# A change to a kernel

A Trainium2 kernel in raw Bass. Each change is traced through the code before it is run; then its result is given, and at the end why.

## The inputs

The reference program's inputs, by name, type and shape:

~~~text
r_dense_features: float32 [2048, 128]
ids: int32 [2048, 26]
tbl_0: float32 [1250, 128]
tbl_1: float32 [12500, 128]
tbl_2: float32 [1250, 128]
tbl_3: float32 [1250, 128]
tbl_4: float32 [125000, 128]
tbl_5: float32 [1250, 128]
tbl_6: float32 [1000, 128]
tbl_7: float32 [1000, 128]
tbl_8: float32 [1250, 128]
tbl_9: float32 [1000, 128]
tbl_10: float32 [12500, 128]
tbl_11: float32 [12500, 128]
tbl_12: float32 [1000, 128]
tbl_13: float32 [1250, 128]
tbl_14: float32 [1000, 128]
tbl_15: float32 [1000, 128]
tbl_16: float32 [1250, 128]
tbl_17: float32 [1000, 128]
tbl_18: float32 [1000, 128]
tbl_19: float32 [1250, 128]
tbl_20: float32 [1000, 128]
tbl_21: float32 [1000, 128]
tbl_22: float32 [12500, 128]
tbl_23: float32 [1250, 128]
tbl_24: float32 [12500, 128]
tbl_25: float32 [12500, 128]
W_top1: float32 [479, 512]
b_top1: float32 [512]
W_top2: float32 [512, 256]
b_top2: float32 [256]
W_top3: float32 [256, 1]
~~~

## The kernel

This version passes the check below.

~~~python
import concourse.bass as bass
from concourse import mybir
from contextlib import ExitStack
BATCH = 2048
DIM = 128
TABLE_ROWS = [1250, 12500, 1250, 1250, 125000, 1250, 1000, 1000, 1250, 1000, 12500, 12500, 1000,
              1250, 1000, 1000, 1250, 1000, 1000, 1250, 1000, 1000, 12500, 1250, 12500, 12500]
N_TABLES = len(TABLE_ROWS)
FEATURES = N_TABLES + 1
HIDDEN1 = 512
HIDDEN2 = 256
TILE = 128
N_TILES = BATCH // TILE
SLOTS = 2
GROUPS = N_TILES // SLOTS
GCOLS = SLOTS * TILE
LAST = GROUPS - 1
N_ONEHOT = 9
SMALL = min(TABLE_ROWS)
ONEHOT_TABLES = [f for f in range(N_TABLES) if TABLE_ROWS[f] == SMALL][:N_ONEHOT]
GATHERED_TABLES = [f for f in range(N_TABLES) if f not in ONEHOT_TABLES]
N_GATHERED = len(GATHERED_TABLES)
TABLE_ORDER = GATHERED_TABLES + ONEHOT_TABLES
SPLIT = N_GATHERED + 1
OH_ROWS = 8
OH_PARTS = SMALL // OH_ROWS
OH_HALVES = 1
HALF_ROWS = OH_ROWS // OH_HALVES
HALVES = N_ONEHOT * OH_HALVES
ONEHOT_BUFS = 3
EARLY_TABLES = 3
LOAD_PARTS = 112
PER_BANK = 512 // TILE
BATCH_SIZES = [min(PER_BANK, N_GATHERED - i) for i in range(0, N_GATHERED, PER_BANK)]
T_BATCHES = len(BATCH_SIZES)
EMB_SLOTS = 8
PACK = 4
GMM = TILE // PACK
CHUNK = 8
CHUNKS = GMM // CHUNK
PAIR_G = FEATURES - 1
GRAM_M = PACK * PAIR_G
ROWS = 32
LAST_M = (PACK - 1) * ROWS + PAIR_G
PER_GRAM = CHUNK * 128 // GCOLS
COPIES = -(-N_ONEHOT // 2)
BLOCK = 3
PAIR_KT = 3
BLOCKS = [(0, 0, 0), (12, 0, 78), (24, 0, 120),
          (3, 1, 0), (15, 1, 69), (18, 1, 102),
          (6, 2, 0), (9, 2, 60), (21, 2, 111)]
KT_BLOCKS = [[m for m in BLOCKS if m[1] == kt] for kt in range(PAIR_KT)]
BLOCKS.sort()
KT_ROWS = [127, 126, 126, 128]
BIAS_ROW = 126
KT1 = PAIR_KT + 1
M1 = HIDDEN1 // 128
M2 = HIDDEN2 // 128
N_MOVES = len(BLOCKS)
STORES = [(0, 12), (12, PAIR_G - 12)]
N_STORES = PACK * len(STORES)
def block_size(f):
    return min(BLOCK, PAIR_G - f), PAIR_G - f
def pair_row(f, g):
    place = [0] + [t + 1 for t in TABLE_ORDER]
    i, j = sorted((place[f], place[g + 1]))
    return i * (2 * FEATURES - i - 1) // 2 + j - i - 1
def batch_slot(n):
    slot = n % EMB_SLOTS
    return slot, sum(BATCH_SIZES[k % T_BATCHES] for k in range(slot, n + 1, EMB_SLOTS))
def bank_uses(bank, n):
    return len(range(bank, n, 2))
def batches_after(i):
    return [k for k in range(T_BATCHES) if max(0, N_ONEHOT - 1 - T_BATCHES + k) == i]
def build(nc, dense_t, ids, ids_t, tables, w1, w2, b2, w3, scratch, out):
    fp32 = mybir.dt.float32
    fp32r = mybir.dt.float32r
    i32 = mybir.dt.int32
    ALU = mybir.AluOpType
    ACT = mybir.ActivationFunctionType
    ids_v = ids.rearrange("(p t) f -> p (t f)", t=N_TILES)
    out_v = out.rearrange("(p t) o -> p (t o)", t=N_TILES)
    ctx = ExitStack()
    with ctx:
        def sb(name, shape, dt=fp32):
            return ctx.enter_context(nc.sbuf_tensor(name, shape, dt))
        def pb(name, shape):
            return ctx.enter_context(nc.psum_tensor(name, shape, fp32))
        def sem(name):
            return ctx.enter_context(nc.semaphore(name))
        def over(name, shape):
            with nc.sbuf_tensor(name + "_raw", shape, fp32) as raw:
                pass
            return raw, sb(name + "_low", shape, fp32r)
        def under(name, shape):
            return ctx2.enter_context(nc.sbuf_tensor(name, shape, fp32))
        ids_all = sb("ids_all", [128, N_TILES, N_GATHERED], i32)
        with nc.sbuf_tensor("ids_by_table", [128, GCOLS], i32) as ids_by_table:
            pass
        ids_cast = sb("ids_cast", [128, GCOLS], fp32r)
        emb = sb("emb", [128, EMB_SLOTS, PER_BANK, DIM])
        featT = sb("featT", [128, SLOTS * GMM, FEATURES, PACK])
        gram_all = sb("gram", [GRAM_M, PACK * PAIR_G * GMM])
        gram = gram_all[:, :].rearrange("p (j g k) -> p j g k", j=PACK, g=PAIR_G)
        last_gram = gram_all[0:PAIR_G, :].rearrange("f (g s) -> f g s", g=PAIR_G)
        with ExitStack() as ctx2:
            w1_last = under("w1_last", [128, KT1, HIDDEN1])
            w2_last = under("w2_last", [128, M1, HIDDEN2])
            h1_last = under("h1_last", [128, M1, GCOLS])
            feat_last = under("feat_last", [128, TILE, ROWS])
        table_high = sb("table_high", [OH_PARTS, N_ONEHOT, OH_ROWS * DIM], fp32r)
        table_raw, table_low = over("table", [OH_PARTS, N_ONEHOT, OH_ROWS * DIM])
        row_id_int = sb("row_id_int", [128, OH_ROWS], i32)
        row_id = sb("row_id", [128, OH_ROWS])
        x1 = sb("x1", [128, KT1, GCOLS])
        x1_high = sb("x1_high", [128, KT1, GCOLS], fp32r)
        x1_low = sb("x1_low", [128, KT1, GCOLS], fp32r)
        h1_high = sb("h1_high", [128, M1, GCOLS], fp32r)
        h1_low = sb("h1_low", [128, M1, GCOLS], fp32r)
        h2 = sb("h2", [128, M2, GCOLS])
        y = sb("y", [128, N_TILES])
        w1_high = sb("w1_high", [128, KT1, HIDDEN1], fp32r)
        w1_raw, w1_low = over("w1", [128, KT1, HIDDEN1])
        w2_high = sb("w2_high", [128, M1, HIDDEN2], fp32r)
        w2_raw, w2_low = over("w2", [128, M1, HIDDEN2])
        w3_sb = sb("w3_sb", [128, M2])
        b2_sb = sb("b2_sb", [128, M2])
        ident = sb("ident", [128, 128])
        ident_r = sb("ident_r", [128, 128], fp32r)
        onehot = sb("onehot", [128, ONEHOT_BUFS, HALF_ROWS, GCOLS], fp32r)
        ps_t = [pb(f"ps_t{i}", [128, PER_BANK * TILE]) for i in range(2)]
        ps_g = [pb(f"ps_g{i}", [128, CHUNK, 128]) for i in range(2)]
        ps_m = [pb(f"ps_m{i}", [128, 512]) for i in range(2)]
        ps_y = ps_m[1][:, 0:SLOTS]
        ids_loaded = sem("ids_loaded")
        ids_by_table_loaded = sem("ids_by_table_loaded")
        gathered = [sem(f"gathered{i}") for i in range(EMB_SLOTS)]
        dense_loaded = sem("dense_loaded")
        dense_copied = sem("dense_copied")
        dense_high = sem("dense_high")
        dense_low = sem("dense_low")
        vectors_loaded = sem("vectors_loaded")
        ident_ready = sem("ident_ready")
        row_ids_made = sem("row_ids_made")
        row_ids_cast = sem("row_ids_cast")
        setup_done = sem("setup_done")
        ids_casted = sem("ids_casted")
        table_loaded = [sem(f"table_loaded{i}") for i in range(N_ONEHOT)]
        table_high_made = sem("table_high_made")
        table_low_made = sem("table_low_made")
        table_in_bank = [sem(f"table_in_bank{h}") for h in range(2)]
        weights_loaded = [sem(f"weights_loaded{i}") for i in range(2)]
        weights_high_made = sem("weights_high_made")
        weights_low_made = sem("weights_low_made")
        ids_spread = sem("ids_spread")
        onehot_made = sem("onehot_made")
        onehot_used = sem("onehot_used")
        products_copied = sem("products_copied")
        transposed = sem("transposed")
        bank_copied = [sem(f"bank_copied{i}") for i in range(2)]
        gram_made = sem("gram_made")
        gram_copied = sem("gram_copied")
        last_gram_copied = [sem(f"last_gram_copied{i}") for i in range(2)]
        last_features_made = sem("last_features_made")
        gram_stored = [sem(f"gram_stored{b}") for b in range(SLOTS)]
        x1_packed = sem("x1_packed")
        x1_high_made = sem("x1_high_made")
        x1_low_made = sem("x1_low_made")
        h1_made = sem("h1_made")
        h1_high_made = sem("h1_high_made")
        h1_low_made = sem("h1_low_made")
        h2_made = sem("h2_made")
        h2_copied = sem("h2_copied")
        y_made = sem("y_made")
        y_copied = sem("y_copied")
        last_weights_loaded = sem("last_weights_loaded")
        last_x1_packed = [sem(f"last_x1_packed{kt}") for kt in range(PAIR_KT)]
        last_h1_made = sem("last_h1_made")
        last_h1_even = sem("last_h1_even")
        last_h1_odd = sem("last_h1_odd")
        last_h2_made = sem("last_h2_made")
        last_h2_even = sem("last_h2_even")
        last_h2_odd = sem("last_h2_odd")
        out_stored = sem("out_stored")
        def features(f, n, b=None):
            packs = slice(0, SLOTS * GMM) if b is None else slice(b * GMM, (b + 1) * GMM)
            return featT[:, packs, f:f + n, :].rearrange("d m f j -> d f m j")
        def last_features(f, n):
            return feat_last[:, :, f:f + n].rearrange("d s f -> d f s")
        def onehot_rows(q, i, n):
            at = i % PER_GRAM * GCOLS
            buffer = ps_g[0 if q == 0 else i // PER_GRAM % 2]
            return buffer[:, :, :].rearrange("p k n -> p (k n)")[:, at:at + n * GCOLS]
        def transposed_batch(q, b, i):
            n = (SLOTS * q + b) * T_BATCHES + i
            k = BATCH_SIZES[i]
            src = ps_t[n % 2][:, 0:k * TILE]
            if (q, b) == (LAST, 1):
                return last_features(1 + i * PER_BANK, k), src.rearrange("d (f s) -> d f s", f=k)
            return features(1 + i * PER_BANK, k, b), src.rearrange("d (f m j) -> d f m j", f=k, j=PACK)
        def tile_cols(b):
            return slice(b * TILE, (b + 1) * TILE)
        def gram_copy(b, c):
            n = b * CHUNKS + c
            src = ps_g[n % 2][0:GRAM_M, :, 0:GRAM_M].rearrange("p k (g j) -> p j g k", j=PACK)
            return gram[:, :, :, c * CHUNK:(c + 1) * CHUNK], src
        def last_gram_copy(c, s):
            at = s * GMM + c * CHUNK
            src = ps_g[c % 2][s * ROWS:s * ROWS + PAIR_G, :, s * PAIR_G:(s + 1) * PAIR_G]
            return last_gram[:, :, at:at + CHUNK], src.rearrange("f k g -> f g k")
        def last_block(f, kt, row):
            n, g = block_size(f)
            return x1[row:row + n * g, kt, tile_cols(1)], last_gram[f:f + n, f:PAIR_G, :]
        def h_bank(m):
            return ps_m[m % 2][:, 0:GCOLS]
        last_h1_banks = [ps[:, 0:TILE] for ps in ps_m + ps_t]
        last_h2_banks = [ps_g[1][:, m * CHUNK // 2, :] for m in range(M2)]
        last_y = ps_g[0][:, 0, 0:SLOTS]
        table_banks = [ps_g[1][0:OH_PARTS, h * CHUNK // 2:(h + 1) * CHUNK // 2, :].rearrange("p k n -> p (k n)")
                       for h in range(2)]
        table_halves = [slice(h * PER_BANK * TILE, (h + 1) * PER_BANK * TILE) for h in range(2)]
        weights = [(w1.rearrange("(k p) n -> p k n", p=128), w1_raw, w1_high, w1_low),
                   (w2.rearrange("(k p) n -> p k n", p=128), w2_raw, w2_high, w2_low)]
        WEIGHT_PARTS = [(0, k, k + 1) for k in range(KT1)] + [(1, k, k + 2) for k in range(0, M1, 2)]
        def weight_bank(n):
            w, first, last = WEIGHT_PARTS[n]
            return ps_m[n % 2][:, :].rearrange("p (k n) -> p k n", k=last - first)
        block = ctx.enter_context(nc.Block())
        @block.sync
        def _(sp):
            sp.dma_start(ids_all[:, :, :].rearrange("p t f -> p (t f)"), ids_v).then_inc(ids_loaded, 16)
            for i in range(N_ONEHOT):
                src = tables[ONEHOT_TABLES[i]].rearrange("(p k) d -> p (k d)", k=OH_ROWS)
                for p in (slice(0, LOAD_PARTS), slice(LOAD_PARTS, OH_PARTS)):
                    sp.dma_start(table_raw[p, i, :], src[p, :]).then_inc(table_loaded[i], 16)
            for n, (src, raw, _, _) in enumerate(weights):
                sp.dma_start(raw[:, :, :], src).then_inc(weights_loaded[n], 16)
            def store_gram(q, b):
                sp.wait_ge(gram_copied, CHUNKS * (SLOTS * q + b + 1))
                if q > 1:
                    sp.wait_ge(x1_packed, 16 * N_MOVES * (q - 1))
                for j in range(PACK):
                    for f, n in STORES:
                        sp.dma_start(scratch[q % 2, f:f + n, f:PAIR_G, b * TILE + j * GMM:b * TILE + (j + 1) * GMM],
                                     gram[f * PACK + j:(f + n - 1) * PACK + j + 1:PACK, j, f:PAIR_G, :])\
                            .then_inc(gram_stored[b], 16)
            def pack_x1(q, tiles):
                if q > 0:
                    sp.wait_ge(x1_high_made, q)
                    sp.wait_ge(x1_low_made, q)
                for b in range(tiles):
                    sp.wait_ge(gram_stored[b], 16 * N_STORES * (q + 1))
                for f, kt, row in BLOCKS:
                    n, g = block_size(f)
                    cols = slice(0, tiles * TILE)
                    sp.dma_start(x1[row:row + n * g, kt, cols], scratch[q % 2, f:f + n, f:PAIR_G, cols])\
                        .then_inc(x1_packed, 16)
            def load_dense(q):
                sp.wait_ge(dense_copied, q)
                sp.wait_ge(dense_high, q)
                sp.wait_ge(dense_low, q)
                sp.dma_start(x1[:, PAIR_KT, :], dense_t[:, q * GCOLS:(q + 1) * GCOLS]).then_inc(dense_loaded, 16)
            for q in range(LAST):
                store_gram(q, 0)
                load_dense(q + 1)
                store_gram(q, 1)
                pack_x1(q, SLOTS)
            sp.wait_ge(onehot_used, HALVES * GROUPS)
            sp.dma_start(w1_last[:, :, :], weights[0][0]).then_inc(last_weights_loaded, 16)
            sp.dma_start(w2_last[:, :, :], weights[1][0]).then_inc(last_weights_loaded, 16)
            store_gram(LAST, 0)
            pack_x1(LAST, 1)
            sp.wait_ge(last_gram_copied[0], CHUNKS)
            sp.wait_ge(last_gram_copied[1], CHUNKS)
            for move in KT_BLOCKS[0]:
                sp.dma_start(*last_block(*move)).then_inc(last_x1_packed[0], 16)
            sp.wait_ge(y_copied, GROUPS)
            sp.dma_start(out_v, y[:, :]).then_inc(out_stored, 16)
            sp.wait_ge(out_stored, 16)
        @block.gpsimd
        def _(pool):
            pool.memset(ident[:, :], 0.0).then_inc(ident_ready, 1)
            pool.wait_ge(ident_ready, 1)
            pool.affine_select(out=ident[:, :], in_=ident[:, :], compare_op=ALU.not_equal, fill=1.0,
                               base=0, pattern=[[-1, 128]], channel_multiplier=1).then_inc(ident_ready, 1)
            pool.iota(row_id_int[:, :], pattern=[[1, OH_ROWS]], base=0, channel_multiplier=OH_ROWS)\
                .then_inc(row_ids_made, 1)
            pool.wait_ge(ids_loaded, 16)
            for t in range(N_TILES):
                for i in range(T_BATCHES):
                    n = t * T_BATCHES + i
                    slot, _ = batch_slot(n)
                    if n >= EMB_SLOTS:
                        pool.wait_ge(transposed, n - EMB_SLOTS + 1)
                    for k in range(BATCH_SIZES[i]):
                        f = i * PER_BANK + k
                        pool.indirect_dma_start(
                            out=emb[:, slot, k, :], out_offset=None, in_=tables[GATHERED_TABLES[f]][:, :],
                            in_offset=bass.IndirectOffsetOnAxis(ap=ids_all[:, t, f:f + 1], axis=0),
                        ).then_inc(gathered[slot], 16)
            pool.wait_ge(x1_high_made, LAST)
            pool.wait_ge(x1_low_made, LAST)
            pool.wait_ge(last_gram_copied[0], CHUNKS)
            pool.wait_ge(last_gram_copied[1], CHUNKS)
            for move in KT_BLOCKS[2]:
                pool.dma_start(*last_block(*move)).then_inc(last_x1_packed[2], 16)
        @block.tensor
        def _(pe):
            def spread_ids(q, i):
                row = i * GROUPS + q
                nc.tensor.matmul(ps_m[i % 2][:, 0:GCOLS], ident_r[:, row:row + 1].to_broadcast([128, 128]),
                                 ids_cast[:, :], start=True, stop=True).then_inc(ids_spread, 1)
            def onehot_product(q, i):
                if q == 0:
                    pe.wait_ge(table_high_made, i + 1)
                    pe.wait_ge(table_low_made, 2 * (i + 1))
                    if i >= PER_GRAM:
                        pe.wait_ge(products_copied, (i - PER_GRAM) // 2 + 1)
                elif i in (0, PER_GRAM):
                    pe.wait_ge(gram_copied, CHUNKS * SLOTS * q - (1 if i == 0 else 0))
                elif i == 2 * PER_GRAM:
                    pe.wait_ge(products_copied, COPIES * q + 1)
                for h in range(OH_HALVES):
                    half = q * HALVES + i * OH_HALVES + h
                    pe.wait_ge(onehot_made, half + 1)
                    for k in range(HALF_ROWS):
                        r = h * HALF_ROWS + k
                        for part in (table_high, table_low):
                            last = nc.tensor.matmul(
                                onehot_rows(q, i, 1), part[:, i, r * DIM:(r + 1) * DIM],
                                onehot[0:OH_PARTS, half % ONEHOT_BUFS, k, :],
                                start=(r == 0 and part is table_high),
                                stop=(r == OH_ROWS - 1 and part is table_low))
                    last.then_inc(onehot_used, 1)
                if i + 3 < N_ONEHOT:
                    pe.wait_ge(onehot_made, q * HALVES + (i + 2) * OH_HALVES)
                    spread_ids(q, i + 3)
            def transpose_batch(q, b, i):
                n = (SLOTS * q + b) * T_BATCHES + i
                slot, count = batch_slot(n)
                pe.wait_ge(gathered[slot], 16 * count)
                if n >= 2:
                    pe.wait_ge(bank_copied[n % 2], bank_uses(n % 2, n))
                for k in range(BATCH_SIZES[i]):
                    last = nc.tensor.transpose(ps_t[n % 2][:, k * TILE:(k + 1) * TILE], emb[:, slot, k, :], ident[:, :])
                last.then_inc(transposed, 1)
            def products_and_transposes(q):
                for i in range(N_ONEHOT):
                    onehot_product(q, i)
                    for k in batches_after(i):
                        transpose_batch(q, 0, k)
            def features_ready(q, b):
                for bank in range(2):
                    pe.wait_ge(bank_copied[bank], bank_uses(bank, (SLOTS * q + b + 1) * T_BATCHES))
                if b == 0:
                    pe.wait_ge(dense_copied, q + 1)
                    pe.wait_ge(products_copied, COPIES * (q + 1))
                elif q == LAST:
                    pe.wait_ge(last_features_made, 3)
            def gram_chunk(q, b, c):
                n = b * CHUNKS + c
                if n >= 2:
                    pe.wait_ge(gram_copied, SLOTS * CHUNKS * q + n - 1)
                for k in range(CHUNK):
                    m = b * GMM + c * CHUNK + k
                    last = nc.tensor.matmul(ps_g[n % 2][0:GRAM_M, k, 0:GRAM_M],
                                            featT[:, m, 0:PAIR_G, :].rearrange("d f j -> d (f j)"),
                                            featT[:, m, 1:FEATURES, :], start=True, stop=True)
                last.then_inc(gram_made, 1)
            def last_gram_chunk(c):
                if c >= 2:
                    pe.wait_ge(last_gram_copied[0], c - 1)
                    pe.wait_ge(last_gram_copied[1], c - 1)
                else:
                    pe.wait_ge(gram_copied, SLOTS * CHUNKS * LAST + CHUNKS + c - 1)
                for k in range(CHUNK):
                    s = (c * CHUNK + k) * PACK
                    rows = feat_last[:, s:s + PACK, :].rearrange("d s f -> d (s f)")[:, 0:LAST_M]
                    last = nc.tensor.matmul(ps_g[c % 2][0:LAST_M, k, 0:GRAM_M], rows,
                                            feat_last[:, s:s + PACK, 1:FEATURES], start=True, stop=True)
                last.then_inc(gram_made, 1)
            def split_products(out, w_high, w_low, x_high, x_low, first, final):
                nc.tensor.matmul(out, w_high, x_high, start=first, stop=False)
                nc.tensor.matmul(out, w_high, x_low, start=False, stop=False)
                return nc.tensor.matmul(out, w_low, x_high, start=False, stop=final)
            def x1_ready(u):
                pe.wait_ge(x1_high_made, u + 1)
                pe.wait_ge(x1_low_made, u + 1)
                pe.wait_ge(dense_high, u + 1)
                pe.wait_ge(dense_low, u + 1)
                if u == 0:
                    pe.wait_ge(weights_high_made, len(WEIGHT_PARTS))
                    pe.wait_ge(weights_low_made, len(WEIGHT_PARTS))
            def layer1(u, m):
                if m == 1 and u > 0:
                    pe.wait_ge(y_copied, u)
                if m >= 2:
                    pe.wait_ge(h1_low_made, M1 * u + m - 1)
                for kt in range(KT1):
                    n = KT_ROWS[kt]
                    w = slice(m * 128, (m + 1) * 128)
                    last = split_products(h_bank(m), w1_high[0:n, kt, w], w1_low[0:n, kt, w],
                                          x1_high[0:n, kt, :], x1_low[0:n, kt, :], kt == 0, kt == KT1 - 1)
                last.then_inc(h1_made, 1)
            def layer2(u):
                def products(m, kts):
                    w = slice(m * 128, (m + 1) * 128)
                    for kt in kts:
                        last = split_products(h_bank(m), w2_high[:, kt, w], w2_low[:, kt, w],
                                              h1_high[:, kt, :], h1_low[:, kt, :], kt == 0, kt == M1 - 1)
                    return last
                pe.wait_ge(h1_low_made, M1 * (u + 1) - 1)
                products(0, range(M1 - 1))
                pe.wait_ge(h1_low_made, M1 * (u + 1))
                products(1, range(M1 - 1))
                for m in range(M2):
                    products(m, [M1 - 1]).then_inc(h2_made, 1)
            def layer3(u):
                pe.wait_ge(h2_copied, M2 * (u + 1))
                if u == 0:
                    pe.wait_ge(vectors_loaded, 32)
                for b in range(SLOTS):
                    for kt in range(M2):
                        last = nc.tensor.matmul(ps_y[:, b:b + 1], h2[:, kt, tile_cols(b)], w3_sb[:, kt:kt + 1],
                                                start=(kt == 0), stop=(kt == M2 - 1))
                last.then_inc(y_made, 1)
            def last_layer1(b, kts):
                for kt in kts:
                    if kt < PAIR_KT and b == 1:
                        pe.wait_ge(last_x1_packed[kt], 16 * len(KT_BLOCKS[kt]))
                    n = KT_ROWS[kt]
                    for m in range(M1):
                        last = nc.tensor.matmul(last_h1_banks[m], w1_last[0:n, kt, m * 128:(m + 1) * 128],
                                                x1[0:n, kt, tile_cols(b)], start=(kt == PAIR_KT), stop=(kt == PAIR_KT - 1))
                        if kt == PAIR_KT - 1:
                            last.then_inc(last_h1_made, 1)
            def last_layer2(b):
                for kt in range(M1):
                    if b == 0:
                        pe.wait_ge(last_h1_odd, kt + 1)
                    elif kt % 2 == 0:
                        pe.wait_ge(last_h1_even, kt // 2 + 1)
                    else:
                        pe.wait_ge(last_h1_odd, M1 + kt // 2 + 1)
                    for m in range(M2):
                        last = nc.tensor.matmul(last_h2_banks[m], w2_last[:, kt, m * 128:(m + 1) * 128],
                                                h1_last[:, kt, tile_cols(b)], start=(kt == 0), stop=(kt == M1 - 1))
                        if kt == M1 - 1:
                            last.then_inc(last_h2_made, 1)
            def last_layer3(b):
                pe.wait_ge(last_h2_even, b + 1)
                pe.wait_ge(last_h2_odd, b + 1)
                for kt in range(M2):
                    last = nc.tensor.matmul(last_y[:, b:b + 1], h2[:, kt, tile_cols(b)], w3_sb[:, kt:kt + 1],
                                            start=(kt == 0), stop=(kt == M2 - 1))
                return last
            def first_tile(q):
                products_and_transposes(q)
                if q > 1:
                    layer3(q - 2)
                transpose_batch(q, 1, 0)
                features_ready(q, 0)
                for c in range(CHUNKS):
                    gram_chunk(q, 0, c)
                transpose_batch(q, 1, 1)
            pe.wait_ge(ids_casted, 1)
            pe.wait_ge(setup_done, 2)
            for i in range(2):
                spread_ids(0, i)
            pe.wait_ge(row_ids_cast, 1)
            pe.wait_ge(onehot_made, OH_HALVES)
            spread_ids(0, 2)
            for q in range(LAST):
                first_tile(q)
                if q > 0:
                    x1_ready(q - 1)
                for m in range(M1):
                    if q > 0:
                        layer1(q - 1, m)
                    if 2 + m < T_BATCHES:
                        transpose_batch(q, 1, 2 + m)
                if q > 0:
                    layer2(q - 1)
                features_ready(q, 1)
                for c in range(CHUNKS):
                    gram_chunk(q, 1, c)
                    if c == 0:
                        if q > 0:
                            pe.wait_ge(h2_copied, M2 * q)
                        else:
                            pe.wait_ge(weights_low_made, len(WEIGHT_PARTS))
                        for i in range(2):
                            spread_ids(q + 1, i)
                    if c == 2:
                        pe.wait_ge(onehot_made, (q + 1) * HALVES + OH_HALVES)
                        spread_ids(q + 1, 2)
            first_tile(LAST)
            x1_ready(LAST - 1)
            for m in range(M1):
                layer1(LAST - 1, m)
                if m == 1:
                    transpose_batch(LAST, 1, 2)
            layer2(LAST - 1)
            transpose_batch(LAST, 1, 3)
            layer3(LAST - 1)
            pe.wait_ge(last_weights_loaded, 32)
            pe.wait_ge(dense_loaded, 16 * GROUPS)
            pe.wait_ge(x1_packed, 16 * N_MOVES * GROUPS)
            pe.wait_ge(y_copied, LAST)
            for bank in range(2):
                pe.wait_ge(bank_copied[bank], bank_uses(bank, N_TILES * T_BATCHES - 1))
            last_layer1(0, [PAIR_KT] + list(range(PAIR_KT)))
            pe.wait_ge(last_h1_odd, M1)
            transpose_batch(LAST, 1, 4)
            features_ready(LAST, 1)
            for c in range(CHUNKS):
                last_gram_chunk(c)
            pe.wait_ge(last_gram_copied[0], CHUNKS)
            pe.wait_ge(last_gram_copied[1], CHUNKS)
            last_layer2(0)
            last_layer1(1, [PAIR_KT])
            last_layer3(0)
            last_layer1(1, range(PAIR_KT))
            last_layer2(1)
            last_layer3(1).then_inc(y_made, 1)
        @block.vector
        def _(dve):
            def make_half(q, i, h):
                half = q * HALVES + i * OH_HALVES + h
                dve.wait_ge(ids_spread, N_ONEHOT * q + i + 1)
                if half >= ONEHOT_BUFS:
                    dve.wait_ge(onehot_used, half - ONEHOT_BUFS + 1)
                shape = [128, HALF_ROWS, GCOLS]
                rows = row_id[:, h * HALF_ROWS:(h + 1) * HALF_ROWS]
                nc.vector.tensor_tensor(
                    onehot[:, half % ONEHOT_BUFS, :, :], ps_m[i % 2][:, 0:GCOLS].unsqueeze(1).to_broadcast(shape),
                    rows.unsqueeze(2).to_broadcast(shape), ALU.is_equal).then_inc(onehot_made, 1)
            def make_halves(q, first, last):
                for n in range(first, last):
                    make_half(q, n // OH_HALVES, n % OH_HALVES)
            def copy_transposes(q, i):
                n = (SLOTS * q + 1) * T_BATCHES + i
                dve.wait_ge(transposed, n + 1)
                nc.vector.tensor_copy(*transposed_batch(q, 1, i)).then_inc(bank_copied[n % 2], 1)
            def copy_last_gram(c):
                dve.wait_ge(gram_made, SLOTS * CHUNKS * LAST + CHUNKS + c + 1)
                if c == 0:
                    dve.wait_ge(gram_stored[0], 16 * N_STORES * GROUPS)
                for s in range(PACK // 2, PACK):
                    last = nc.vector.tensor_copy(*last_gram_copy(c, s))
                last.then_inc(last_gram_copied[1], 1)
            def split_x1(q):
                dve.wait_ge(x1_high_made, q + 1)
                at = slice(0, 128), slice(0, PAIR_KT)
                nc.vector.tensor_sub(x1_low[at], x1[at], x1_high[at].bitcast(fp32)).then_inc(x1_low_made, 1)
            def split_dense(q):
                dve.wait_ge(dense_high, q + 1)
                nc.vector.tensor_sub(x1_low[:, PAIR_KT, :], x1[:, PAIR_KT, :],
                                     x1_high[:, PAIR_KT, :].bitcast(fp32)).then_inc(dense_low, 1)
            def split_h1(u, m):
                dve.wait_ge(h1_high_made, M1 * u + m + 1)
                nc.vector.scalar_tensor_tensor(
                    h1_low[:, m, :], h_bank(m), 0.0, h1_high[:, m, :].bitcast(fp32),
                    op0=ALU.max, op1=ALU.subtract).then_inc(h1_low_made, 1)
            def split_weights(n):
                w, first, last = WEIGHT_PARTS[n]
                dve.wait_ge(weights_high_made, n + 1)
                _, _, high, low = weights[w]
                k = slice(first, last)
                nc.vector.tensor_sub(low[:, k, :], weight_bank(n), high[:, k, :].bitcast(fp32))\
                    .then_inc(weights_low_made, 1)
            dve.wait_ge(row_ids_made, 1)
            nc.vector.tensor_copy(row_id[:, :], row_id_int[:, :]).then_inc(row_ids_cast, 1)
            nc.vector.memset(x1[96:128, 0:PAIR_KT, :], 1.0).then_inc(setup_done, 1)
            dve.wait_ge(ident_ready, 2)
            nc.vector.tensor_copy(ident_r[:, :], ident[:, :]).then_inc(setup_done, 1)
            dve.wait_ge(ids_by_table_loaded, 16)
            nc.vector.tensor_copy(ids_cast[:, :], ids_by_table[:, :]).then_inc(ids_casted, 1)
            dve.wait_ge(row_ids_cast, 1)
            make_halves(0, 0, OH_HALVES)
            for i in range(N_ONEHOT):
                for h, part in enumerate(table_halves):
                    dve.wait_ge(table_in_bank[h], i + 1)
                    nc.vector.tensor_sub(table_low[:, i, part], table_banks[h],
                                         table_high[:, i, part].bitcast(fp32)).then_inc(table_low_made, 1)
                if i + 1 < N_ONEHOT:
                    make_halves(0, (i + 1) * OH_HALVES, (i + 2) * OH_HALVES)
            for q in range(GROUPS):
                if q > 0:
                    make_halves(q, ONEHOT_BUFS, HALVES)
                if q == LAST:
                    dve.wait_ge(onehot_used, HALVES * GROUPS)
                    nc.vector.memset(feat_last[:, :, FEATURES:ROWS], 0.0).then_inc(last_features_made, 1)
                copy_transposes(q, 0)
                if q > 0:
                    split_x1(q - 1)
                copy_transposes(q, 1)
                if q == LAST:
                    continue
                if q == 0:
                    split_weights(0)
                for m in range(M1):
                    if q > 0:
                        split_h1(q - 1, m)
                    if 2 + m < T_BATCHES:
                        copy_transposes(q, 2 + m)
                    if q == 0:
                        split_weights(m + 1)
                if q == 0:
                    split_weights(M1 + 1)
                split_dense(q)
                make_halves(q + 1, 0, ONEHOT_BUFS)
            for m in range(M1):
                split_h1(LAST - 1, m)
                if m == 1:
                    copy_transposes(LAST, 2)
            def last_relu1(b, m):
                dve.wait_ge(last_h1_made, b * M1 + m + 1)
                nc.vector.tensor_scalar(h1_last[:, m, tile_cols(b)], last_h1_banks[m], 0.0, None, op0=ALU.max)\
                    .then_inc(last_h1_odd, 1)
            copy_transposes(LAST, 3)
            for m in range(M1):
                last_relu1(0, m)
            copy_transposes(LAST, 4)
            for c in range(CHUNKS):
                copy_last_gram(c)
            dve.wait_ge(vectors_loaded, 32)
            for b in range(SLOTS):
                if b == 1:
                    for m in range(1, M1, 2):
                        last_relu1(b, m)
                dve.wait_ge(last_h2_made, b * M2 + 2)
                nc.vector.tensor_scalar(h2[:, 1, tile_cols(b)], last_h2_banks[1], b2_sb[:, 1:2], 0.0,
                                        op0=ALU.add, op1=ALU.max).then_inc(last_h2_odd, 1)
        @block.scalar
        def _(act):
            act.dma_start(ids_by_table[:, :], ids_t).then_inc(ids_by_table_loaded, 16)
            act.dma_start(x1[:, PAIR_KT, :], dense_t[:, 0:GCOLS]).then_inc(dense_loaded, 16)
            with nc.allow_non_contiguous_dma(reason="512 values, once"):
                act.dma_start(b2_sb[:, :], b2.rearrange("(m p) -> p m", p=128)).then_inc(vectors_loaded, 16)
                act.dma_start(w3_sb[:, :], w3.rearrange("(m p) o -> p (m o)", p=128)).then_inc(vectors_loaded, 16)
            def split_table(i):
                act.wait_ge(table_loaded[i], 32)
                nc.scalar.activation(table_high[:, i, :], table_raw[:, i, :], ACT.Copy)\
                    .then_inc(table_high_made, 1)
                for h, part in enumerate(table_halves):
                    if i > 0:
                        act.wait_ge(table_low_made, 2 * (i - 1) + h + 1)
                    nc.scalar.activation(table_banks[h], table_raw[:, i, part], ACT.Copy)\
                        .then_inc(table_in_bank[h], 1)
            for i in range(EARLY_TABLES):
                split_table(i)
            def copy_products(q, j):
                n = min(2, N_ONEHOT - 2 * j)
                act.wait_ge(onehot_used, HALVES * q + OH_HALVES * (2 * j + n))
                nc.scalar.activation(
                    features(SPLIT + 2 * j, n),
                    onehot_rows(q, 2 * j, n).rearrange("d (f m j) -> d f m j", f=n, j=PACK),
                    ACT.Copy).then_inc(products_copied, 1)
            def copy_transposes(q, i):
                n = SLOTS * q * T_BATCHES + i
                act.wait_ge(transposed, n + 1)
                nc.scalar.activation(*transposed_batch(q, 0, i), ACT.Copy).then_inc(bank_copied[n % 2], 1)
            def copy_first_half(q):
                act.wait_ge(dense_loaded, 16 * (q + 1))
                nc.scalar.activation(featT[:, :, 0, :].rearrange("d (b k) j -> d b k j", b=SLOTS),
                                     x1[:, PAIR_KT, :].rearrange("d (b j k) -> d b k j", b=SLOTS, j=PACK),
                                     ACT.Copy).then_inc(dense_copied, 1)
                for i in range(N_ONEHOT):
                    if q == 0 and EARLY_TABLES + i < N_ONEHOT:
                        split_table(EARLY_TABLES + i)
                    if i % 2 == 1 or i == N_ONEHOT - 1:
                        copy_products(q, i // 2)
                    for k in batches_after(i):
                        copy_transposes(q, k)
            def copy_gram(q, b, c):
                act.wait_ge(gram_made, CHUNKS * (SLOTS * q + b) + c + 1)
                if c == 0 and (q, b) != (0, 0):
                    act.wait_ge(gram_stored[1 - b], 16 * N_STORES * (q + b))
                dst, src = gram_copy(b, c)
                nc.scalar.activation(dst, src, ACT.Copy).then_inc(gram_copied, 1)
            def copy_last_gram(c):
                act.wait_ge(gram_made, SLOTS * CHUNKS * LAST + CHUNKS + c + 1)
                if c == 0:
                    act.wait_ge(gram_stored[0], 16 * N_STORES * GROUPS)
                for s in range(PACK // 2):
                    last = nc.scalar.activation(*last_gram_copy(c, s), ACT.Copy)
                last.then_inc(last_gram_copied[0], 1)
            def split_x1(q):
                act.wait_ge(x1_packed, 16 * N_MOVES * (q + 1))
                at = slice(0, 128), slice(0, PAIR_KT)
                nc.scalar.activation(x1_high[at], x1[at], ACT.Copy).then_inc(x1_high_made, 1)
            def split_dense():
                nc.scalar.activation(x1_high[:, PAIR_KT, :], x1[:, PAIR_KT, :], ACT.Copy).then_inc(dense_high, 1)
            def relu1(u):
                for m in range(M1):
                    act.wait_ge(h1_made, M1 * u + m + 1)
                    nc.scalar.activation(h1_high[:, m, :], h_bank(m), ACT.Relu).then_inc(h1_high_made, 1)
            def relu2(u):
                for m in range(M2):
                    act.wait_ge(h2_made, M2 * u + m + 1)
                    nc.scalar.activation(h2[:, m, :], h_bank(m), ACT.Relu, bias=b2_sb[:, m:m + 1])\
                        .then_inc(h2_copied, 1)
            def copy_scores(u):
                act.wait_ge(y_made, u + 1)
                nc.scalar.activation(y[:, SLOTS * u:SLOTS * (u + 1)], ps_y, ACT.Copy).then_inc(y_copied, 1)
            def split_weights(n):
                w, first, last = WEIGHT_PARTS[n]
                act.wait_ge(weights_loaded[w], 16)
                _, raw, high, _ = weights[w]
                k = slice(first, last)
                if n < 2:
                    act.wait_ge(onehot_made, HALVES)
                else:
                    act.wait_ge(weights_low_made, n - 1)
                nc.scalar.activation(weight_bank(n), raw[:, k, :], ACT.Copy)
                nc.scalar.activation(high[:, k, :], raw[:, k, :], ACT.Copy)\
                    .then_inc(weights_high_made, 1)
            for q in range(GROUPS):
                copy_first_half(q)
                if q > 0:
                    split_x1(q - 1)
                if q > 1:
                    copy_scores(q - 2)
                for c in range(CHUNKS):
                    copy_gram(q, 0, c)
                if q == LAST:
                    continue
                if q == 0:
                    for n in range(len(WEIGHT_PARTS)):
                        split_weights(n)
                else:
                    relu1(q - 1)
                split_dense()
                if q == 1:
                    act.wait_ge(vectors_loaded, 32)
                if q > 0:
                    relu2(q - 1)
                for c in range(CHUNKS):
                    copy_gram(q, 1, c)
            relu1(LAST - 1)
            relu2(LAST - 1)
            copy_scores(LAST - 1)
            act.wait_ge(onehot_used, HALVES * GROUPS)
            act.wait_ge(dense_copied, GROUPS)
            act.wait_ge(products_copied, COPIES * GROUPS)
            for f, n in ((0, 1), (SPLIT, N_ONEHOT)):
                nc.scalar.activation(last_features(f, n).rearrange("d f (m j) -> d f m j", j=PACK), features(f, n, 1),
                                     ACT.Copy).then_inc(last_features_made, 1)
            for c in range(CHUNKS):
                copy_last_gram(c)
            act.wait_ge(x1_low_made, LAST)
            act.wait_ge(last_gram_copied[0], CHUNKS)
            act.wait_ge(last_gram_copied[1], CHUNKS)
            for move in KT_BLOCKS[1]:
                act.dma_start(*last_block(*move)).then_inc(last_x1_packed[1], 16)
            for b in range(SLOTS):
                for m in range(0, M1, 2) if b == 1 else []:
                    act.wait_ge(last_h1_made, b * M1 + m + 1)
                    nc.scalar.activation(h1_last[:, m, tile_cols(b)], last_h1_banks[m], ACT.Relu)\
                        .then_inc(last_h1_even, 1)
                act.wait_ge(last_h2_made, b * M2 + 1)
                nc.scalar.activation(h2[:, 0, tile_cols(b)], last_h2_banks[0], ACT.Relu, bias=b2_sb[:, 0:1])\
                    .then_inc(last_h2_even, 1)
            act.wait_ge(y_made, GROUPS)
            nc.scalar.activation(y[:, SLOTS * LAST:], last_y, ACT.Copy).then_inc(y_copied, 1)
def w1_rows(a, b1, np):
    rows = np.zeros((KT1, 128, HIDDEN1), a.dtype)
    for f0, kt, row in BLOCKS:
        n, g = block_size(f0)
        for f in range(f0, f0 + n):
            for k in range(f, PAIR_G):
                rows[kt, row + (f - f0) * g + k - f0] = a[pair_row(f, k)]
    rows[0, BIAS_ROW] = b1
    rows[PAIR_KT] = a[FEATURES * (FEATURES - 1) // 2:]
    return rows.reshape(KT1 * 128, HIDDEN1)
def kernel(**inputs):
    import numpy as _np
    import concourse.bacc as _bacc
    from concourse import mybir as _mybir
    from concourse.bass_utils import run_bass_kernel_spmd as _run
    nc = _bacc.Bacc("TRN2", target_bir_lowering=False, num_devices=1)
    by_tile = _np.asarray(inputs["r_dense_features"]).reshape(TILE, N_TILES, DIM).transpose(2, 1, 0)
    inputs["dense_t"] = by_tile.reshape(DIM, BATCH)
    in_packs = _np.arange(TILE).reshape(PACK, GMM).T.reshape(TILE)
    inputs["ids"] = _np.asarray(inputs["ids"]).reshape(TILE, N_TILES, N_TABLES)[in_packs].reshape(BATCH, N_TABLES)
    by_table = inputs["ids"].reshape(TILE, GROUPS, SLOTS, N_TABLES).transpose(3, 1, 2, 0)
    inputs["ids_t"] = by_table[(ONEHOT_TABLES + GATHERED_TABLES)[:128 // GROUPS]].reshape(128, GCOLS)
    names = ["dense_t", "ids", "ids_t"] + [f"tbl_{f}" for f in range(N_TABLES)]
    names += ["W_top1", "W_top2", "b_top2", "W_top3"]
    arrays, args = {}, {}
    for name in names:
        a = inputs[name]
        if name == "ids":
            a = a[:, GATHERED_TABLES]
        if name == "W_top1":
            a = w1_rows(_np.asarray(a), _np.asarray(inputs["b_top1"]), _np)
        a = _np.ascontiguousarray(a)
        arrays[f"in_{name}_dram"] = a
        args[name] = nc.dram_tensor(f"in_{name}_dram", a.shape, _mybir.dt.from_np(a.dtype), kind="ExternalInput").ap()
    out = nc.dram_tensor("out_0_dram", (BATCH, 1), _mybir.dt.float32, kind="ExternalOutput").ap()
    scratch = nc.dram_tensor("gram_dram", (2, PAIR_G, PAIR_G, GCOLS), _mybir.dt.float32, kind="Internal").ap()
    build(nc, args["dense_t"], args["ids"], args["ids_t"], [args[f"tbl_{f}"] for f in range(N_TABLES)],
          args["W_top1"], args["W_top2"], args["b_top2"], args["W_top3"], scratch, out)
    r = _run(nc, [arrays], core_ids=[0])
    return r.results[0]["out_0_dram"]
~~~

## The check

Each version is built for the chip and then run in the instruction-level simulator with its race detector on. The run must end, and the outputs must be finite and agree with the reference within bounds. A version can fail by a data race, a semaphore race, a deadlock, NaN or inf, wrong values, a read of memory that it has not written, or a refusal by the build. The simulator fills memory that was never written with NaN and refuses most reads of bytes that still belong to an earlier tile.

## Change 1, to the kernel above

~~~diff
--- before.py
+++ after.py
@@ -159,7 +159,7 @@
         transposed = sem("transposed")
         bank_copied = [sem(f"bank_copied{i}") for i in range(2)]
         gram_made = sem("gram_made")
-        gram_copied = sem("gram_copied")
+        gram_copied = [sem(f"gram_copied{i}") for i in range(2)]
         last_gram_copied = [sem(f"last_gram_copied{i}") for i in range(2)]
         last_features_made = sem("last_features_made")
         gram_stored = [sem(f"gram_stored{b}") for b in range(SLOTS)]
@@ -236,7 +236,8 @@
             for n, (src, raw, _, _) in enumerate(weights):
                 sp.dma_start(raw[:, :, :], src).then_inc(weights_loaded[n], 16)
             def store_gram(q, b):
-                sp.wait_ge(gram_copied, CHUNKS * (SLOTS * q + b + 1))
+                for by in range(2):
+                    sp.wait_ge(gram_copied[by], CHUNKS // 2 * (SLOTS * q + b + 1))
                 if q > 1:
                     sp.wait_ge(x1_packed, 16 * N_MOVES * (q - 1))
                 for j in range(PACK):
@@ -317,7 +318,7 @@
                     if i >= PER_GRAM:
                         pe.wait_ge(products_copied, (i - PER_GRAM) // 2 + 1)
                 elif i in (0, PER_GRAM):
-                    pe.wait_ge(gram_copied, CHUNKS * SLOTS * q - (1 if i == 0 else 0))
+                    pe.wait_ge(gram_copied[i // PER_GRAM], CHUNKS // 2 * SLOTS * q)
                 elif i == 2 * PER_GRAM:
                     pe.wait_ge(products_copied, COPIES * q + 1)
                 for h in range(OH_HALVES):
@@ -360,7 +361,7 @@
             def gram_chunk(q, b, c):
                 n = b * CHUNKS + c
                 if n >= 2:
-                    pe.wait_ge(gram_copied, SLOTS * CHUNKS * q + n - 1)
+                    pe.wait_ge(gram_copied[n % 2], CHUNKS // 2 * SLOTS * q + n // 2)
                 for k in range(CHUNK):
                     m = b * GMM + c * CHUNK + k
                     last = nc.tensor.matmul(ps_g[n % 2][0:GRAM_M, k, 0:GRAM_M],
@@ -372,7 +373,7 @@
                     pe.wait_ge(last_gram_copied[0], c - 1)
                     pe.wait_ge(last_gram_copied[1], c - 1)
                 else:
-                    pe.wait_ge(gram_copied, SLOTS * CHUNKS * LAST + CHUNKS + c - 1)
+                    pe.wait_ge(gram_copied[c], CHUNKS // 2 * (SLOTS * LAST + 1))
                 for k in range(CHUNK):
                     s = (c * CHUNK + k) * PACK
                     rows = feat_last[:, s:s + PACK, :].rearrange("d s f -> d (s f)")[:, 0:LAST_M]
@@ -542,6 +543,11 @@
                 n = (SLOTS * q + 1) * T_BATCHES + i
                 dve.wait_ge(transposed, n + 1)
                 nc.vector.tensor_copy(*transposed_batch(q, 1, i)).then_inc(bank_copied[n % 2], 1)
+            def copy_gram(q, b, c):
+                dve.wait_ge(gram_made, CHUNKS * (SLOTS * q + b) + c + 1)
+                if c == 1 and (q, b) != (0, 0):
+                    dve.wait_ge(gram_stored[1 - b], 16 * N_STORES * (q + b))
+                nc.vector.tensor_copy(*gram_copy(b, c)).then_inc(gram_copied[1], 1)
             def copy_last_gram(c):
                 dve.wait_ge(gram_made, SLOTS * CHUNKS * LAST + CHUNKS + c + 1)
                 if c == 0:
@@ -592,8 +598,10 @@
                     dve.wait_ge(onehot_used, HALVES * GROUPS)
                     nc.vector.memset(feat_last[:, :, FEATURES:ROWS], 0.0).then_inc(last_features_made, 1)
                 copy_transposes(q, 0)
+                copy_gram(q, 0, 1)
                 if q > 0:
                     split_x1(q - 1)
+                copy_gram(q, 0, 3)
                 copy_transposes(q, 1)
                 if q == LAST:
                     continue
@@ -609,7 +617,11 @@
                 if q == 0:
                     split_weights(M1 + 1)
                 split_dense(q)
-                make_halves(q + 1, 0, ONEHOT_BUFS)
+                make_halves(q + 1, 0, 1)
+                copy_gram(q, 1, 1)
+                make_halves(q + 1, 1, 2)
+                copy_gram(q, 1, 3)
+                make_halves(q + 1, 2, ONEHOT_BUFS)
             for m in range(M1):
                 split_h1(LAST - 1, m)
                 if m == 1:
@@ -663,6 +675,7 @@
                 nc.scalar.activation(*transposed_batch(q, 0, i), ACT.Copy).then_inc(bank_copied[n % 2], 1)
             def copy_first_half(q):
                 act.wait_ge(dense_loaded, 16 * (q + 1))
+                act.wait_ge(gram_made, CHUNKS * SLOTS * q)
                 nc.scalar.activation(featT[:, :, 0, :].rearrange("d (b k) j -> d b k j", b=SLOTS),
                                      x1[:, PAIR_KT, :].rearrange("d (b j k) -> d b k j", b=SLOTS, j=PACK),
                                      ACT.Copy).then_inc(dense_copied, 1)
@@ -678,7 +691,7 @@
                 if c == 0 and (q, b) != (0, 0):
                     act.wait_ge(gram_stored[1 - b], 16 * N_STORES * (q + b))
                 dst, src = gram_copy(b, c)
-                nc.scalar.activation(dst, src, ACT.Copy).then_inc(gram_copied, 1)
+                nc.scalar.activation(dst, src, ACT.Copy).then_inc(gram_copied[0], 1)
             def copy_last_gram(c):
                 act.wait_ge(gram_made, SLOTS * CHUNKS * LAST + CHUNKS + c + 1)
                 if c == 0:
@@ -718,11 +731,11 @@
                     .then_inc(weights_high_made, 1)
             for q in range(GROUPS):
                 copy_first_half(q)
-                if q > 0:
-                    split_x1(q - 1)
                 if q > 1:
                     copy_scores(q - 2)
-                for c in range(CHUNKS):
+                for c in range(0, CHUNKS, 2):
+                    if q > 0 and c == 2:
+                        split_x1(q - 1)
                     copy_gram(q, 0, c)
                 if q == LAST:
                     continue
@@ -736,7 +749,7 @@
                     act.wait_ge(vectors_loaded, 32)
                 if q > 0:
                     relu2(q - 1)
-                for c in range(CHUNKS):
+                for c in range(0, CHUNKS, 2):
                     copy_gram(q, 1, c)
             relu1(LAST - 1)
             relu2(LAST - 1)
~~~

### Trace

**1. Hunks in order.**
- `gram_copied` becomes two semaphores.
- `store_gram` waits on both at `2*(2q+b+1)`.
- `onehot_product` waits on `gram_copied[i // PER_GRAM]` at `4q`.
- `gram_chunk` waits on `gram_copied[n % 2]` at `4q + n//2`.
- `last_gram_chunk` waits on `gram_copied[c]` at `2*(2*LAST+1)`.
- The vector engine gets `copy_gram` (`ps_g[1]` to `gram`), called for c = 1 and 3, between `copy_transposes`, `split_x1` and the `make_halves` calls.
- The scalar engine's `copy_first_half` gains a wait on `gram_made` at `8q`. Its copies increment `gram_copied[0]` and run for c = 0 and 2. `split_x1` moves between them, after `copy_scores`.

Constants: CHUNKS = 4, T_BATCHES = 5 (17 gathered tables), PER_GRAM = 4, GROUPS = 8, LAST = 7, N_STORES = 8, HALVES = 9.

**2. Counts.** Each tile yields two even and two odd chunks, and `n = b*4 + c` keeps the parity of c. So `gram_copied[0]` is raised only by scalar and `gram_copied[1]` only by vector, each by 4 a group before the last. `gram_chunk` n=2 waits [0] >= 4q+1 (chunk 0 copied); n=3 waits [1] >= 4q+1; n=5 waits [1] >= 4q+2 (chunk 3); n=7 waits [1] >= 4q+3 (chunk 5). Each is exactly the previous user of the buffer. `last_gram_chunk` waits for 30 = 4*7+2, both copies of that parity in tile (7,0). Counts close.

**3. Can a product overwrite a gram chunk still being read?** For q>0, i = 0..3 write `ps_g[0]` after [0] >= 4q, so chunk 6 of q-1 is out. i = 4..7 write `ps_g[1]` after [1] >= 4q, so chunk 7 is out. i=8 returns to `ps_g[0]` under `products_copied`, 5q+1. Each `ps_g` is 4 KiB, two whole banks, so vector reading `ps_g[1]` shares no bank with the tensor engine or scalar in `ps_g[0]`. For n = 0 and 1 no wait is coded in `gram_chunk`, but `features_ready(q, 0)` waits `products_copied` at 5(q+1), covering products in both buffers. At q=0 `ps_g[1]` held `table_banks`; their last reader is covered by `table_low_made` >= 18 in `onehot_product(0, 8)`.

**4. `featT` reuse.** Scalar no longer copies chunk 7, so its in-order position no longer proves that the matmuls of (q-1,1,3) have read `featT`. Does the dense copy of group q overwrite it? `act.wait_ge(gram_made, CHUNKS * SLOTS * q)` needs 8q, the last chunk of q-1, before the dense copy, and the product and transpose copies follow it. Vector's slot-1 writes wait for `transposed` from a later tensor instruction; the Trainium skill states that matmuls complete in program order. At q=0 the wait is for 0, true at once.

**5. `gram` reuse.** Vector chunk 1 of (q,0) waits `gram_stored[1]` >= 128q; of (q,1) it waits `gram_stored[0]` >= 128(q+1). These are all DMAs of the preceding tile. Chunk 3 follows on the same queue behind that wait. Scalar has the same wait at c=0. The two engines write columns k = 8..15, 24..31 against 0..7, 16..23, so the bytes differ. `store_gram` reads all columns after both counts. Could the waits meet different increments? The next store to that semaphore needs vector's own later copies, so none can be in flight. `copy_last_gram` waits `gram_stored[0]` >= 1024, reached only after both engines' copies of (7,0).

**6. Deadlock around tile 0, q=3.** The tensor engine does transpose (3,1,0), chunks 0 to 3, then transpose (3,1,1). Vector does transposes (3,0), chunk 1, `split_x1(2)`, chunk 3, transposes (3,1). Chunk 1 needs `gram_stored[1]` >= 384; the store of (2,1) needs both counts at 12, made by `copy_gram(2,1,3)` and scalar's (2,1,2), both earlier on their queues. Scalar does chunk 0, `split_x1(2)`, chunk 2. `split_x1(2)` waits `x1_packed` >= 432 from `pack_x1(2, 2)`, which needs x1_high/low of 2, made in group 2. It needs nothing from tile (3,0). Vector's `split_x1` then needs `x1_high_made` 3. The tensor engine meanwhile stands at chunk 3 at most, waiting [1] >= 13, already given by vector chunk 1. No cycle.

**7. Deadlock around tile 1.** After chunk 4 the tensor engine spreads ids 0 and 1 of q+1, runs chunk 5, chunk 6, waits `onehot_made` 9(q+1)+1, spreads id 2, and runs chunk 7 behind [1] >= 4q+3. Vector: half 0 (needs the spread after chunk 4), chunk 5, half 1, chunk 7, half 2. Half 0 precedes chunk 5's copy, which precedes chunk 7's matmul; half 1 needs only id 1. Half 2 needs id 2, spread before chunk 7. `onehot_used` for these is at most 9(q+1), from products already done. Chunk 5's copy needs `gram_stored[0]`; `store_gram(q,0)` sits before `load_dense(q+1)` in the sync queue, so it does not hang on `dense_low`. No cycle.

**8. Does the new scalar wait close a cycle?** `gram_made` >= 8q needs chunk 7 of q-1, which needs vector's chunk 5 copy, half 0, `h2_copied` 2(q-1) and scalar's chunk 4 copy; the scalar items precede `copy_first_half(q)`. `dense_loaded` 16(q+1) needs `dense_low` q, from vector before `make_halves(q, 0, 1)`. Closed.

**9. Moved scalar work.** `copy_scores(q-2)` now precedes `split_x1(q-1)`; `y_made` q-1 comes from `layer3(q-2)`, issued before tile 0's gram chunks. `x1_high` was last read by `layer1(q-2)`, whose `h1_made` scalar already awaited in `relu1(q-2)`. `x1_low` likewise follows `split_h1`. At q=0 no split occurs, and `split_weights` follows chunk 2 on scalar; vector reaches `split_weights(0)` after chunk 3 and transpose (0,1).

**10. Last group.** Vector: halves 3 to 8, memset, transposes 0, chunk 1, `split_x1(6)`, chunk 3, transposes 1. Scalar: chunk 0, `split_x1(6)`, chunk 2, then `relu1(6)`. The tensor engine's `x1_ready(6)` needs counts 7, both made. `store_gram(7,0)` waits 30 on each. `onehot_used` 72 precedes tile 0's chunks, so the sync queue gets past it.

**11. Legality.** `tensor_copy(*gram_copy(b, c))` reads fp32 PSUM and writes fp32 SBUF on vector: 104 partitions from 0, free dims 4, 26, 8, the same rank as `copy_transposes`. One PSUM input is allowed. One more semaphore fits.

**12. Weighing.** No fault was met. The riskiest change is scalar overwriting `featT` while chunk 7 of the previous group is read; `act.wait_ge(gram_made, CHUNKS * SLOTS * q)` closes it. Next is the interleave of halves and odd chunks. The forecast is a pass.

Verdict before the run: it passes the check (chance of passing: 93 in 100).

### Result

The version passed the check. It also gave the right result on a Trainium2 chip.

## Why change 1 passed

A near version failed with a data race:

~~~text
RaceCondition: Single-core race (core 0)
WRITE(featT) without proper synchronization with prior op READ(featT) which is PE instruction #247, but this WRITE is only synchronized with PE instructions through #245.
Prior Instruction I-1600 :  PE Matmult wait:S[gram_copied1]>=3 out=[dt.float32@ps_g1_set:[[1024, 104], [1, 104]]] in=[dt.float32@featT_set+6052:[[6912, 128], [1, 104]], dt.float32@featT_set+6048:[[6912, 128], [1, 104]]] start_tensor_calc=True stop_tensor_calc=True tile_size=(128, 128) tile_position=(0, 0) 
[cut]
~~~

From that version to this one:

~~~diff
--- before.py
+++ after.py
@@ -676,4 +676,5 @@
             def copy_first_half(q):
                 act.wait_ge(dense_loaded, 16 * (q + 1))
+                act.wait_ge(gram_made, CHUNKS * SLOTS * q)
                 nc.scalar.activation(featT[:, :, 0, :].rearrange("d (b k) j -> d b k j", b=SLOTS),
                                      x1[:, PAIR_KT, :].rearrange("d (b j k) -> d b k j", b=SLOTS, j=PACK),
~~~

The weakest place is `featT` reuse between groups. In the kernel before the change, scalar copied every chunk. Its `act.wait_ge(gram_made, CHUNKS * (SLOTS * q + b) + c + 1)` for chunk 7 therefore ran before the next `copy_first_half`, after the tensor engine had read all of `featT`. After the change vector copies the odd chunks, and scalar's last such wait covers chunk 6 only.

The added `act.wait_ge(gram_made, CHUNKS * SLOTS * q)` restores the order: at q=1 it asks for 8, all chunks of group 0.

The near version lacks only that line. Its message names a read by PE #247 with `S[gram_copied1]>=3`, which is `gram_chunk(0, 1, 3)`: n = 7, so 0 + 7 // 2 = 3. Offset 6048 is 56 × 108, pack 56, the first of that chunk. The WRITE was synchronized only through #245. The message does not print the writer; it is likely the scalar copy into `featT[:, :, 0, :]` for group 1. The deciding rule comes from the message and code: a write must be ordered by a wait after another engine's last read of those bytes. The Trainium skill agrees that the engines are independent and meet only through semaphores.

The trace in hindsight. The forecast was right. Step 4 decided it, naming both the lost chunk 7 wait and the line that replaces it. Step 6 has a false sentence: "The tensor engine meanwhile stands at chunk 3 at most". Vector's chunk 1 copy precedes its `split_x1(2)` and gives `gram_copied[1]` 13, so the tensor engine can issue chunk 3 and transpose (3,1,1). It is then held at `x1_ready(2)`, which asks for 3. The absence of a cycle stands, since neither split needs anything beyond that point. The other counts recompute, among them 30, 432, 1024 and 72. The pass settles in the simulator the deadlock doubts of steps 6 to 8 and the `gram` reuse of step 5. The chip run gave the right result.

To carry over. When part of one engine's copies moves to another engine, list what each removed wait also ordered, here the next group's `featT` writes behind the last chunk's matmuls, and find the line that now orders it.
